# A change to a kernel

A Trainium2 kernel in Tile for eight cores. Each change is traced through the code before it is run; then its result is given, and at the end why.

## The inputs

From the reference program:

~~~python
kernel_name = 'mk_adaln_d1_jaxref_r4_b24731'
~~~

The reference program's inputs, by name, type and shape, before any split over the cores:

~~~text
L0_attn_x: bfloat16 [1, 4096, 256]
L0_attn_Wq: bfloat16 [256, 256]
L0_attn_Wk: bfloat16 [256, 256]
L0_attn_Wv: bfloat16 [256, 256]
L0_attn_Wg: bfloat16 [256, 256]
L0_attn_Wgk1: bfloat16 [256, 16]
L0_attn_Wgk2: bfloat16 [16, 256]
L0_attn_bgk2: bfloat16 [256]
L0_attn_gamma: bfloat16 [256]
L0_attn_beta: bfloat16 [256]
L0_attn_Wout: bfloat16 [256, 256]
L0_ffn_W1: bfloat16 [8, 256, 1024]
L0_ffn_b1: bfloat16 [8, 1024]
L0_ffn_W2: bfloat16 [8, 1024, 256]
L0_ffn_b2: bfloat16 [8, 256]
L0_ffn_Wr: bfloat16 [256, 8]
L0_ffn_br: bfloat16 [8]
L0_c: bfloat16 [1, 256]
L0_wmod: bfloat16 [256, 1536]
~~~

## The kernel

This version passes the check below.

~~~python
import numpy as np
import ml_dtypes
from contextlib import ExitStack
import concourse.bass as bass
import concourse.tile as tile
from concourse import mybir
from concourse.libnrt import PhysicalAddress
from concourse.replica_groups import get_dma_mask_from_physical, logical_to_physical_core_id
F32 = mybir.dt.float32
BF = mybir.dt.bfloat16
ACT = mybir.ActivationFunctionType
ALU = mybir.AluOpType
NPBF = ml_dtypes.bfloat16
GROUPS = [list(range(8))]
NOSYNC = mybir.DependencyInfo(mybir.DependencyClass.NoSync, mybir.DependencyReason.DATA)
SYNC = mybir.DependencyInfo(mybir.DependencyClass.Sync, mybir.DependencyReason.DATA)
CAP = 192
WIN = 128
def input_shard_spec():
    return {"L0_attn_x": (None, ("core_a", "core_b", "hbm"), None)}
def _consts():
    i = np.arange(128)
    ident = np.eye(128)
    causal = (i[:, None] <= i[None, :]).astype(np.float32)
    tri_mid = (causal - 0.5) * (-1.0 / 16)
    strict = (i[:, None] < i[None, :]).astype(np.float32)
    same = (i[:, None] // 16 == i[None, :] // 16).astype(np.float32)
    blk = (i[:, None] // 16 == np.arange(8)[None, :]).astype(np.float32)
    par = ((i[:, None] // 16) % 2 == np.arange(2)[None, :]).astype(np.float32)
    vmask = (i[:, None] % 16 == np.arange(16)[None, :]).astype(np.float32)
    coef = np.zeros((4, 12), np.float32)
    for c in range(4):
        for n in range(1, 4):
            coef[c, n - 1] = float(c == n)
        for n in range(4):
            coef[c, 3 + n] = 1.0 if c < n else (0.5 if c == n else 0.0)
            coef[c, 7 + n] = 0.5 if c == n else 0.0
        coef[c, 11] = 1.0
    coef = np.broadcast_to((coef * (-1.0 / 16)).reshape(1, 48), (128, 48))
    iota = np.broadcast_to(np.arange(1, CAP + 1)[None, :], (128, CAP))
    up = (np.arange(4)[:, None] // 2 + np.arange(8)[None, :]) % 2 == 0
    sgn = np.broadcast_to(np.where(up, 1.0, -1.0).reshape(1, 32), (128, 32))
    off = np.broadcast_to(np.where(up, 1.0, float(CAP)).reshape(1, 32), (128, 32))
    slots = np.stack([i + 1, np.where(i < 64, i + 129, i - 63), i + 65], axis=1)
    a = np.concatenate([ident, tri_mid, same, blk, par, vmask, coef], axis=1)
    b = np.concatenate([causal, strict, np.ones((128, 128)), iota, sgn, off, slots], axis=1)
    return a, b
def _rank_table():
    t = np.zeros((8, 2), np.float32)
    t[1:, 0] = 1.0
    return t
def kernel(tc: tile.TileContext, ins: dict, outs: list) -> None:
    nc = tc.nc
    out = outs[0]
    x_d = ins["L0_attn_x"]
    T = x_d.shape[1]
    NT = T // 128
    V, S, G, P, Y = nc.vector, nc.scalar, nc.gpsimd, nc.tensor, nc.sync
    ca_np, cb_np = _consts()
    NA, NB = ca_np.shape[1], cb_np.shape[1]
    csta_d = nc.inline_tensor(ca_np.astype(NPBF), name="k_consts_a")
    cstb_d = nc.inline_tensor(cb_np.astype(NPBF), name="k_consts_b")
    rank_d = nc.inline_tensor(_rank_table(), name="k_rank")
    pid_y = nc.sync.partition_id()
    pid_v = nc.vector.partition_id()
    state = {"pre": None, "since": []}
    def preload(name):
        p = S.preload_act_table_set(name)
        for i in state["since"]:
            tc.add_manual_dep(p.ins, i.ins.name, NOSYNC, reason="table order")
        if state["pre"] is not None:
            tc.add_manual_dep(p.ins, state["pre"].ins.name, NOSYNC, reason="table order")
        state["pre"], state["since"] = p, []
    def act(*a, **k):
        i = S.activation(*a, **k)
        tc.add_manual_dep(i.ins, state["pre"].ins.name, NOSYNC, reason="table order")
        state["since"].append(i)
        return i
    with ExitStack() as es:
        sb = es.enter_context(tc.sbuf_pool(name="sb", bufs=1))
        wk = es.enter_context(tc.sbuf_pool(name="wk", bufs=2))
        ps = es.enter_context(tc.psum_pool(name="ps", bufs=1))
        def pt(shape, dt, name, tag, bufs):
            return ps.tile(shape, dt, name=name, tag=tag, bufs=bufs)
        tr = lambda shape, dt, name: pt(shape, dt, name, "tr", 2)
        mm = lambda shape, dt, name: pt(shape, dt, name, "mm", 2)
        sct = lambda shape, dt, name: pt(shape, dt, name, "sc", 2)
        acct = lambda shape, dt, name: pt(shape, dt, name, "acc", 2)
        preload("natural_log_exp_and_others")
        kview = lambda n: ins[n][:].rearrange("(k p) n -> p k n", p=128)
        x_sb = sb.tile([128, NT, 256], BF, name="x_sb")
        xv = x_d[0].rearrange("(j p) d -> p j d", p=128)
        Y.dma_start(out=x_sb[:, 0:2, :], in_=xv[:, 0:2, :])
        csta = sb.tile([128, NA], BF, name="csta")
        c_sb = sb.tile([128, 2], BF, name="c_sb")
        S.dma_start(out=c_sb[:], in_=ins["L0_c"][0].rearrange("(k p) -> p k", p=128))
        S.dma_start(out=csta[:], in_=csta_d[:, :])
        Y.dma_start(out=x_sb[:, 2:4, :], in_=xv[:, 2:4, :])
        wmod = sb.tile([128, 2, 1536], BF, name="wmod")
        wm_v = ins["L0_wmod"][:].rearrange("(k p) n -> p k n", p=128)
        Y.dma_start(out=wmod[:, :, 0:512], in_=wm_v[:, :, 0:512])
        wgk1 = sb.tile([128, 2, 16], BF, name="wgk1")
        S.dma_start(out=wgk1[:], in_=kview("L0_attn_Wgk1"))
        wgk2 = sb.tile([17, 256], BF, name="wgk2")
        G.dma_start(out=wgk2[0:16, :], in_=ins["L0_attn_Wgk2"][:, :])
        G.dma_start(out=wgk2[16:17, :], in_=ins["L0_attn_bgk2"][:].unsqueeze(0))
        wq = sb.tile([128, 2, 256], BF, name="wq")
        wkv = sb.tile([128, 2, 512], BF, name="wkv", tag="r_wkv")
        wg = sb.tile([128, 2, 256], BF, name="wg")
        wo = sb.tile([128, 2, 256], BF, name="wo")
        Y.dma_start(out=wkv[:, :, 0:256], in_=kview("L0_attn_Wk"))
        Y.dma_start(out=wkv[:, :, 256:512], in_=kview("L0_attn_Wv"))
        Y.dma_start(out=wq[:], in_=kview("L0_attn_Wq"))
        rank_sb = sb.tile([128, 2], F32, name="rank_sb")
        Y.dma_start(out=rank_sb[:], in_=rank_d[bass.ds(pid_y, 1), :].broadcast_to([128, 2]))
        cstb = sb.tile([128, NB], BF, name="cstb")
        Y.dma_start(out=cstb[:], in_=cstb_d[:, :])
        Y.dma_start(out=wmod[:, :, 512:1536], in_=wm_v[:, :, 512:1536])
        Y.dma_start(out=wg[:], in_=kview("L0_attn_Wg"))
        Y.dma_start(out=wo[:], in_=kview("L0_attn_Wout"))
        rows = sb.tile([68, 128], BF, name="rows")
        Y.dma_start(out=rows[64:66, :], in_=ins["L0_attn_gamma"][:].rearrange("(k p) -> k p", p=128))
        Y.dma_start(out=rows[66:68, :], in_=ins["L0_attn_beta"][:].rearrange("(k p) -> k p", p=128))
        Y.dma_start(out=rows[0:64, :], in_=ins["L0_ffn_b1"][:].rearrange("e (b p) -> (e b) p", p=128))
        wr = sb.tile([128, 2, 8], BF, name="wr")
        Y.dma_start(out=wr[:], in_=kview("L0_ffn_Wr"))
        br = sb.tile([1, 8], BF, name="br")
        Y.dma_start(out=br[:], in_=ins["L0_ffn_br"][:].unsqueeze(0))
        b2 = sb.tile([8, 256], BF, name="b2")
        Y.dma_start(out=b2[:], in_=ins["L0_ffn_b2"][:, :])
        w1 = [sb.tile([128, 2, 1024], BF, name=f"w1_{e}") for e in range(8)]
        w2 = [sb.tile([128, 8, 256], BF, name=f"w2_{e}") for e in range(8)]
        def load_expert(e):
            a = Y.dma_start(out=w1[e][:], in_=ins["L0_ffn_W1"][e].rearrange("(k p) n -> p k n", p=128))
            b = Y.dma_start(out=w2[e][:], in_=ins["L0_ffn_W2"][e].rearrange("(b p) n -> p b n", p=128))
            return a, b
        EARLY = 1
        for e in range(EARLY):
            load_expert(e)
        o0 = 0
        def cut(t, n):
            nonlocal o0
            o0 += n
            return t[:, o0 - n : o0]
        ident = cut(csta, 128)
        tri_mid = cut(csta, 128)
        same = cut(csta, 128)
        blk = cut(csta, 8)
        par_b = cut(csta, 2)
        vmask = cut(csta, 16)
        coef = cut(csta, 48)
        o0 = 0
        causal = cut(cstb, 128)
        strict = cut(cstb, 128)
        onesm = cut(cstb, 128)
        iota = cut(cstb, CAP)
        sgn = cut(cstb, 32)
        off = cut(cstb, 32)
        slots = cut(cstb, 3)
        ENG = mybir.EngineType
        es.enter_context(manual := ExitStack())
        manual.enter_context(tc.manual_schedule(engines={ENG.PE, ENG.DVE, ENG.Activation, ENG.Pool}))
        warm = sb.tile([128, 512], BF, name="warm")
        V.memset(warm[:], 0.0)
        eps = sb.tile([128, 1], F32, name="eps")
        V.memset(eps[:], 1e-5)
        ones = sb.tile([1, 128], BF, name="ones")
        V.memset(ones[:], 1.0)
        z1T = sb.tile([17, T], BF, name="z1T")
        G.memset(z1T[:], 1.0)
        R = sb.tile([128, 2, 13, 16], BF, name="R")
        G.memset(R[:], 0.0)
        st_in = sb.tile([128, 264], F32, name="st_in")
        G.memset(st_in[:], 0.0)
        lt = sb.tile([128, NT, 32], F32, name="lt")
        G.memset(lt[:], 0.0)
        onesf = sb.tile([128, 128], F32, name="onesf")
        G.memset(onesf[:], 1.0)
        Pms = [sb.tile([128, NT, 2, CAP], BF, name=f"Pm{i}") for i in range(2)]
        for t in Pms:
            G.memset(t[:], 0.0)
        wps = acct([128, 512], F32, "wps")
        def spin(n, w=512):
            for i in range(n):
                P.matmul(wps[:, 0:w], warm[:, 0:128], warm[:, 0:w], start=True, stop=True)
        spin(10)
        def stats(xin, mv):
            st = wk.tile([128, 6], F32, name="st", bufs=4)
            V.bn_stats(st[:], xin)
            V.bn_aggr(mv, st[:])
        def rstd(var, rs):
            act(rs, var, ACT.Ln, bias=eps[:])
            act(rs, rs, ACT.Exp, scale=-0.5)
        mv1 = sb.tile([128, NT, 2], F32, name="mv1")
        rs1 = sb.tile([128, NT], F32, name="rs1")
        sc = sb.tile([128, 2], F32, name="sc")
        act(sc[:], c_sb[:], ACT.Exp, scale=-1.0)
        st1 = sb.tile([128, NT, 6], F32, name="st1")
        V.bn_stats(st1[:, 0, :], x_sb[:, 0, :])
        V.bn_stats(st1[:, 1, :], x_sb[:, 1, :])
        V.bn_stats(st1[:, 2, :], x_sb[:, 2, :])
        V.tensor_scalar(sc[:], sc[:], 1.0, None, ALU.add)
        V.bn_stats(st1[:, 3, :], x_sb[:, 3, :])
        V.reciprocal(sc[:], sc[:])
        for j in range(NT):
            V.bn_aggr(mv1[:, j, :], st1[:, j, :])
        scb = sb.tile([128, 2], BF, name="scb")
        V.tensor_tensor(scb[:], sc[:], c_sb[:], ALU.mult)
        rstd(mv1[:, :, 1], rs1[:])
        preload("softplus")
        xn = sb.tile([128, NT, 256], BF, name="xn", tag="r_xn")
        def ln_apply(j):
            V.tensor_scalar(xn[:, j, :], x_sb[:, j, :], mv1[:, j, 0:1], rs1[:, j : j + 1], ALU.subtract, ALU.mult)
        def mod_mm(offs):
            mp = tr([128, 2 * len(offs)], F32, "mp")
            for vi, o_ in enumerate(offs):
                for b in range(2):
                    for k in range(2):
                        P.matmul(mp[:, vi * 2 + b : vi * 2 + b + 1], wmod[:, k, o_ + b * 128 : o_ + b * 128 + 128],
                                 scb[:, k : k + 1], start=(k == 0), stop=(k == 1))
            return mp
        def tpose(g):
            tp = [tag([128, 2, 128], BF, "tp") for tag in (tr, sct)]
            for i in range(2):
                for k in range(2):
                    P.transpose(tp[k][:, i, :], xn[:, 2 * g + i, k * 128 : k * 128 + 128], ident)
            return tp
        mp = mod_mm((0, 256))
        hT = sb.tile([128, 2, T], BF, name="hT", tag="r_hT")
        m1 = sb.tile([128, 4], F32, name="m1")
        def h_evac(g, tp):
            ts = slice(g * 256, g * 256 + 256)
            V.tensor_scalar(hT[:, 0, ts], tp[0][:].rearrange("p i t -> p (i t)"), m1[:, 2:3], m1[:, 0:1], ALU.mult, ALU.add)
            S.activation(hT[:, 1, ts], tp[1][:].rearrange("p i t -> p (i t)"), ACT.Identity, scale=m1[:, 3:4], bias=m1[:, 1:2])
        def z1(g):
            ts = slice(g * 256, g * 256 + 256)
            z1p = mm([16, 256], F32, "z1p")
            for k in (0, 1):
                P.matmul(z1p[:], wgk1[:, k, :], hT[:, k, ts], start=(k == 0), stop=(k == 1))
            V.tensor_copy(z1T[0:16, ts], z1p[:])
        def z2(g):
            zp = sct([128, 2, 256], F32, "zp")
            for i in range(2):
                P.matmul(zp[:, i, :], z1T[:, (g * 2 + i) * 128 : (g * 2 + i + 1) * 128], wgk2[:], start=True, stop=True)
            return zp
        def kv_proj(g, w0, tag):
            kp = tag([128, 2, 256], F32, "kp")
            for i in range(2):
                j = g * 2 + i
                for k in range(2):
                    P.matmul(kp[:, i, :], hT[:, k, j * 128 : j * 128 + 128], wkv[:, k, w0 : w0 + 256], start=(k == 0), stop=(k == 1))
            return kp
        spin(2)
        tps = []
        for j in range(NT):
            ln_apply(j)
            if j % 2 == 1:
                tps.append(tpose(j // 2))
                spin(1, 384)
            if j == 0:
                V.tensor_copy(m1[:, 0:2], mp[:, 0:2])
                V.tensor_scalar(m1[:, 2:4], mp[:, 2:4], 1.0, None, ALU.add)
        for g in range(2):
            h_evac(g, tps[g])
        for g in range(2):
            z1(g)
            spin(1, 256)
        sp = sb.tile([128, NT, 256], BF, name="sp", tag="r_sp")
        zp0 = z2(0)
        act(sp[:, 0:2, :], zp0[:], ACT.Softplus, scale=-1.0)
        zp1 = z2(1)
        act(sp[:, 2:4, :], zp1[:], ACT.Softplus, scale=-1.0)
        preload("natural_log_exp_and_others")
        kp0 = kv_proj(0, 0, mm)
        k_sb = sb.tile([128, NT, 256], BF, name="k_sb", tag="r_k_sb")
        par = sb.tile([128, 2], F32, name="par")
        V.tensor_copy(par[:], par_b)
        vmf = sb.tile([128, 16], F32, name="vmf")
        V.tensor_copy(vmf[:], vmask)
        V.tensor_copy(k_sb[:, 0:2, :], kp0[:])
        Ep = sb.tile([128, NT, 256], F32, name="Ep")
        vb = sb.tile([128, NT, 256], BF, name="vb", tag="r_vb")
        def cum(g):
            gp = sct([128, 2, 256], F32, "gp")
            for i in range(2):
                P.matmul(gp[:, i, :], tri_mid, sp[:, g * 2 + i, :], start=True, stop=True)
            return gp
        kp1 = kv_proj(1, 0, mm)
        V.tensor_copy(k_sb[:, 2:4, :], kp1[:])
        gp0 = cum(0)
        gp1 = cum(1)
        tcol = tr([128, 2, 12], F32, "tcol")
        for b in range(2):
            for j in range(NT):
                P.matmul(tcol[:, b, :], sp[:, j, b * 128 : b * 128 + 128], coef[:, j * 12 : j * 12 + 12],
                         start=(j == 0), stop=(j == NT - 1))
        vp0 = kv_proj(0, 256, acct)
        vp1 = kv_proj(1, 256, acct)
        ecol = sb.tile([128, 2, 12], F32, name="ecol")
        act(ecol[:], tcol[:], ACT.Exp)
        Em0 = wk.tile([128, 2, 256], F32, name="Em")
        act(Em0[:], gp0[:], ACT.Exp, scale=-1.0)
        Em1 = wk.tile([128, 2, 256], F32, name="Em")
        act(Em1[:], gp1[:], ACT.Exp, scale=-1.0)
        G.tensor_tensor(R[:, :, 1:13, :], ecol[:].unsqueeze(3).broadcast_to([128, 2, 12, 16]),
                        vmf[:].unsqueeze(1).unsqueeze(1).broadcast_to([128, 2, 12, 16]), ALU.mult)
        V.scalar_tensor_tensor(vb[:, 0:2, :], Em0[:], 1e30, vp0[:], ALU.min, ALU.mult)
        V.scalar_tensor_tensor(vb[:, 2:4, :], Em1[:], 1e30, vp1[:], ALU.min, ALU.mult)
        kT = sb.tile([128, 2, T], BF, name="kT", tag="r_kT")
        qT = sb.tile([128, 2, T], BF, name="qT", tag="r_qT")
        qE = sb.tile([128, 2, NT, 2, 128], BF, name="qE")
        def kq_proj(w_ap, dst):
            kp2 = mm([128, T], F32, "kp2")
            for k in range(2):
                P.matmul(kp2[:], w_ap(k), hT[:, k, :], start=(k == 0), stop=(k == 1))
            S.copy(dst, kp2[:])
        kq_proj(lambda k: wkv[:, k, 0:128], kT[:, 0, :])
        kq_proj(lambda k: wq[:, k, 0:128], qT[:, 0, :])
        Dc = tr([128, 2, 13, 16], F32, "Dc")
        kvp = tr([128, NT, 2, 2, 16], F32, "kvp")
        for j in range(NT):
            if j == 2:
                P.matmul(Dc[:].rearrange("p b c v -> p (b c v)"), same, R[:].rearrange("p b c v -> p (b c v)"), start=True, stop=True)
            for b in range(2):
                for qd in range(4):
                    c0 = b * 128 + qd * 32
                    P.matmul(kvp[qd * 32 : qd * 32 + 32, j, b].rearrange("p a v -> p (a v)"), k_sb[:, j, c0 : c0 + 32],
                             vb[:, j, c0 : c0 + 32], start=True, stop=True)
        Ds = sb.tile([128, 2, 13, 16], F32, name="Ds")
        S.copy(Ds[:], Dc[:])
        act(Ep[:, 0:2, :], gp0[:], ACT.Exp)
        act(Ep[:, 2:4, :], gp1[:], ACT.Exp)
        kq_proj(lambda k: wkv[:, k, 128:256], kT[:, 1, :])
        kq_proj(lambda k: wq[:, k, 128:256], qT[:, 1, :])
        mp2 = mod_mm((768, 1024, 512, 1280))
        gpps = []
        for b in range(2):
            gpp = mm([128, T], F32, "gpp")
            for k in range(2):
                P.matmul(gpp[:], wg[:, k, b * 128 : b * 128 + 128], hT[:, k, :], start=(k == 0), stop=(k == 1))
            gpps.append(gpp)
        pay = sb.tile([128, 64], F32, name="pay")
        kve = sb.tile([128, NT, 2, 16], F32, name="kve")
        V.tensor_scalar(kve[:], kvp[:, :, :, 0, :], par[:, 0:1], None, ALU.mult)
        d0 = sb.tile([128, 2, 16, NT], F32, name="d0")
        V.tensor_copy(d0[:], Ds[:, :, 0:4, :].rearrange("p b c v -> p b v c"))
        kvx = sb.tile([128, NT, 2, 16], F32, name="kvx")
        V.scalar_tensor_tensor(kvx[:], kvp[:, :, :, 1, :], par[:, 1:2], kve[:], ALU.mult, ALU.add)
        V.tensor_scalar(pay[:, 32:64].rearrange("p (b v) -> p b v", b=2), Ds[:, :, 12, :], rank_sb[:, 0:1], None, ALU.mult)
        d1 = sb.tile([128, 2, 16, NT], F32, name="d1")
        V.tensor_tensor(d1[:], kvx[:].rearrange("p j b v -> p b v j"), Ds[:, :, 8:12, :].rearrange("p b c v -> p b v c"), ALU.mult)
        pre = sb.tile([128, 2, 16, NT], F32, name="pre")
        V.tensor_tensor_scan(pre[:].rearrange("p b v c -> p (b v c)"), d0[:].rearrange("p b v c -> p (b v c)"),
                             d1[:].rearrange("p b v c -> p (b v c)"), 0.0, ALU.mult, ALU.add)
        V.tensor_copy(pay[:, 0:32].rearrange("p (b v) -> p b v", b=2), pre[:, :, :, NT - 1])
        every = sb.tile([128, 8, 64], F32, name="every")
        with tc.collective(replica_groups=GROUPS, shared_outs=[every[:]], sems=1) as cc:
            (recv,) = cc.sems
            inc = cc.remote_dma_broadcast_einops(every[:], pay[:], remote_sem=recv, repeat="R p f -> S p R f")
            cc.wait_inc(recv, inc, acquire=[every[:]])
        lt_i = V.tensor_tensor(lt[:, 1:NT, :].rearrange("p c (b v) -> p b v c", b=2), pre[:, :, :, 0 : NT - 1],
                               Ds[:, :, 9:12, :].rearrange("p b c v -> p b v c"), ALU.mult)
        for e in range(EARLY, 8):
            for d in load_expert(e):
                tc.add_manual_dep(d.ins, lt_i.ins.name, SYNC, reason="weights after the state exchange")
        for b in range(2):
            qv = qT[:, b, :].rearrange("p (j t) -> p j t", t=128)
            for a in range(2):
                V.tensor_scalar(qE[:, b, :, a, :], qv, par[:, a : a + 1], None, ALU.mult)
        A = sb.tile([128, NT, 4, 4, 128], BF, name="A", tag="big")
        ops = [acct([128, 2, 256], F32, f"op{g}") for g in range(NT // 2)]
        def score(j, qd):
            r0 = qd * 32
            sps = (mm if qd % 2 == 1 else sct)([128, 2, 2, 128], F32, "sps")
            for b in range(2):
                P.matmul(sps[:, b].rearrange("p a t -> p (a t)"), kT[r0 : r0 + 32, b, j * 128 : j * 128 + 128],
                         qE[r0 : r0 + 32, b, j, :, :].rearrange("p a t -> p (a t)"), start=True, stop=True)
            sv = sps[:].rearrange("p b a t -> p (b a) t")
            if qd % 2 == 1:
                raw = wk.tile([128, 4, 128], BF, name="raw", bufs=3)
                S.copy(raw[:], sv)
                G.affine_select(A[:, j, qd], raw[:], [[0, 4], [1, 128]], ALU.is_ge, 0.0, base=0, channel_multiplier=-1)
            else:
                V.tensor_tensor(A[:, j, qd], sv, causal.unsqueeze(1).broadcast_to([128, 4, 128]), ALU.mult)
        def av(j):
            for qd in range(4):
                for b in range(2):
                    for a in range(2):
                        h = b * 8 + qd * 2 + a
                        P.matmul(ops[j // 2][:, j % 2, h * 16 : h * 16 + 16], A[:, j, qd, b * 2 + a, :], vb[:, j, h * 16 : h * 16 + 16],
                                 start=(j % 2 == 0 and qd == 0 and b == 0 and a == 0), stop=False, skip_group_check=True)
        ths, gbf = [], []
        th2 = sb.tile([128, 2, T], BF, name="th2")
        for b in range(2):
            th = th2[:, b, :]
            act(th, gpps[b][:], ACT.Exp, scale=-1.0)
            gc = wk.tile([128, T], BF, name="gc")
            S.copy(gc[:], gpps[b][:])
            ths.append(th)
            gbf.append(gc)
        m2 = sb.tile([128, 8], F32, name="m2")
        V.tensor_copy(m2[:], mp2[:])
        V.tensor_scalar(m2[:, 2:4], m2[:, 2:4], 1.0, None, ALU.add)
        wrf = sb.tile([128, 2, 8], F32, name="wrf")
        wr2 = sb.tile([128, 2, 2, 8], BF, name="wr2")
        for k in range(2):
            G.tensor_scalar(wrf[:, k, :], wr[:, k, :], m2[:, 2 + k : 3 + k], None, ALU.mult)
        G.tensor_copy(wr2[:, 0], wrf[:])
        G.tensor_tensor(wr2[:, 1], wrf[:], wr2[:, 0], ALU.subtract)
        sbc = sb.tile([128, 2, 2], BF, name="sbc")
        G.tensor_copy(sbc[:, 0, :], m2[:, 0:2])
        G.tensor_tensor(sbc[:, 1, :], m2[:, 0:2], sbc[:, 0, :], ALU.subtract)
        score(0, 0)
        score(0, 1)
        g1 = sb.tile([128, 4], F32, name="g1")
        V.tensor_scalar(g1[:], m2[:, 4:8], 0.0, 2.0, ALU.is_ge, ALU.mult)
        gq = sb.tile([128, 4], F32, name="gq")
        V.scalar_tensor_tensor(gq[:], m2[:, 4:8], -1.0, m2[:, 4:8], ALU.mult, ALU.max)
        V.tensor_scalar(gq[:], gq[:], 0.25, None, ALU.max)
        score(0, 2)
        score(0, 3)
        V.scalar_tensor_tensor(g1[:], g1[:], -1.0, gq[:], ALU.add, ALU.mult)
        ghl = sb.tile([128, 2, 4], BF, name="ghl")
        V.tensor_copy(ghl[:, 0, :], g1[:])
        V.tensor_tensor(ghl[:, 1, :], g1[:], ghl[:, 0, :], ALU.subtract)
        score(1, 0)
        score(1, 1)
        evt = sb.tile([128, 64, 8], F32, name="evt")
        V.tensor_copy(evt[:], every[:].rearrange("p r c -> p c r"))
        ef = evt[:].rearrange("p c r -> p (c r)")
        V.tensor_scalar(th2[:], th2[:], 1e30, None, ALU.min)
        thl = sb.tile([128, 2, T], F32, name="thl")
        act(thl[:], th2[:], ACT.Ln, bias=1.0)
        V.tensor_tensor_scan(st_in[:, 1:257], ef[:, 256:512], ef[:, 0:256], 0.0, ALU.mult, ALU.add)
        score(1, 2)
        score(1, 3)
        sS = sb.tile([128, 32], F32, name="sS")
        V.tensor_scalar(sS[:].unsqueeze(2), st_in[:, 0:256].rearrange("p (v r) -> p v r", r=8)[:, :, bass.ds(pid_v, 1)],
                        rank_sb[:, 0:1], None, ALU.mult)
        gbp = tr([128, 512], F32, "gbp")
        for i in range(4):
            for h in range(2):
                P.matmul(gbp[:, i * 128 : i * 128 + 128], ghl[:, h, i : i + 1].broadcast_to([128, 128]), ident, start=(h == 0), stop=(h == 1))
        gab = sb.tile([128, 2, 256], F32, name="gab")
        S.copy(gab[:].rearrange("p i f -> p (i f)"), gbp[:])
        gb_b = gab[:, 1, :]
        av(0)
        cols = sb.tile([128, 68], F32, name="cols")
        cp = tr([128, 68], BF, "cp")
        P.transpose(cp[:], rows[:], ident[0:68, 0:68])
        score(2, 0)
        score(2, 1)
        sd = sb.tile([128, NT, 32], F32, name="sd")
        V.tensor_tensor(sd[:].rearrange("p c (b v) -> p c b v", b=2), Ds[:, :, 4:8, :].rearrange("p b c v -> p c b v"),
                        sS[:].rearrange("p (b v) -> p b v", b=2).unsqueeze(1).broadcast_to([128, NT, 2, 16]), ALU.mult)
        V.tensor_copy(cols[:], cp[:])
        sdb = sb.tile([128, NT, 32], BF, name="sdb")
        V.tensor_tensor(sdb[:], sd[:], lt[:], ALU.add)
        Sm = sb.tile([128, NT, 2, 8, 16], BF, name="Sm")
        def expand():
            V.tensor_tensor(Sm[:].rearrange("p j b h v -> p (j b) h v"), sdb[:].rearrange("p j (b v) -> p (j b) v", b=2).unsqueeze(2).broadcast_to([128, NT * 2, 8, 16]),
                            blk.unsqueeze(1).unsqueeze(3).broadcast_to([128, NT * 2, 8, 16]), ALU.mult)
        wga = sb.tile([128, 2, 256], BF, name="wga")
        for k in range(2):
            G.tensor_tensor(wga[:, k, :], wo[:, k, :], gab[:, 0, :], ALU.mult)
        score(2, 2)
        score(2, 3)
        av(1)
        expand()
        sg = sb.tile([128, 2, T], BF, name="sg")
        sigs = []
        for b in range(2):
            sig = wk.tile([128, T], BF, name="sig")
            act(sig[:], thl[:, b, :], ACT.Exp, scale=-1.0)
            sigs.append(sig)
        V.tensor_tensor(sg[:, 0, :], sigs[0][:], gbf[0][:], ALU.mult)
        V.tensor_tensor(sg[:, 1, :], sigs[1][:], gbf[1][:], ALU.mult)
        wos = sb.tile([128, 2, 256], BF, name="wos")
        wob = sb.tile([128, 2, 256], BF, name="wob")
        for k in range(2):
            V.tensor_scalar(wos[:, k, :], wga[:, k, :], cols[:, 64 + k : 65 + k], None, ALU.mult)
            V.tensor_scalar(wob[:, k, :], wga[:, k, :], cols[:, 66 + k : 67 + k], None, ALU.mult)
        x2 = sb.tile([128, NT, 256], F32, name="x2")
        xn2 = sb.tile([128, NT, 256], BF, name="xn2")
        scs = sb.tile([128, NT, 8], F32, name="scs")
        mx = sb.tile([128, NT, 8], F32, name="mx")
        M = sb.tile([128, NT, 8], BF, name="M")
        Msg = sb.tile([128, NT, 8], BF, name="Msg")
        mv2 = sb.tile([128, NT, 2, 2], F32, name="mv2")
        rs2 = sb.tile([128, NT, 2], F32, name="rs2")
        nm2 = sb.tile([128, NT], F32, name="nm2")
        C = [dict() for _ in range(NT)]
        def s_state(j):
            for b in range(2):
                for a in range(2):
                    P.matmul(ops[j // 2][:, j % 2, b * 128 : b * 128 + 128], qE[:, b, j, a, :],
                             Sm[:, j, b].rearrange("p h v -> p (h v)"), start=False, stop=(j % 2 == 1 and b == 1 and a == 1),
                             skip_group_check=True)
        def s_o(j):
            o = wk.tile([128, 256], F32, name="o")
            V.scalar_tensor_tensor(o[:], Ep[:, j, :], 1e30, ops[j // 2][:, j % 2, :], ALU.min, ALU.mult)
            C[j]["o"] = o
            stats(o[:], mv2[:, j, 0, :])
            rstd(mv2[:, j, 0, 1:2], rs2[:, j, 0:1])
        def s_on(j):
            on = wk.tile([128, 256], BF, name="on")
            V.tensor_scalar(on[:], C[j]["o"][:], mv2[:, j, 0, 0:1], rs2[:, j, 0:1], ALU.subtract, ALU.mult)
            op2 = tr([128, 2, 128], BF, "op2")
            for k in range(2):
                P.transpose(op2[:, k, :], on[:, k * 128 : k * 128 + 128], ident)
            C[j]["op2"] = op2
        def s_y(j):
            pr = (mm if j % 2 == 0 else sct)([128, 256], F32, "pr")
            P.matmul(pr[:], ident, x_sb[:, j, :], start=True, stop=False)
            for k in range(2):
                P.matmul(pr[:], sg[:, k, j * 128 : j * 128 + 128], wob[:, k, :], start=False, stop=False)
            yT = wk.tile([128, 2, 128], BF, name="yT")
            V.tensor_tensor(yT[:], C[j]["op2"][:], sg[:, :, j * 128 : j * 128 + 128], ALU.mult)
            for k in range(2):
                P.matmul(pr[:], yT[:, k, :], wos[:, k, :], start=False, stop=(k == 1))
            C[j]["pr"] = pr
        def s_st2(j):
            stats(C[j]["pr"][:], mv2[:, j, 1, :])
            rstd(mv2[:, j, 1, 1:2], rs2[:, j, 1:2])
        def s_xn2(j):
            V.tensor_scalar(xn2[:, j, :], C[j]["pr"][:], mv2[:, j, 1, 0:1], rs2[:, j, 1:2], ALU.subtract, ALU.mult)
            hp2 = tr([128, 2, 128], BF, "hp2")
            for k in range(2):
                P.transpose(hp2[:, k, :], xn2[:, j, k * 128 : k * 128 + 128], ident)
            C[j]["hp2"] = hp2
        def s_rt(j):
            x2T = wk.tile([128, 2, 128], BF, name="x2T")
            S.copy(x2T[:], C[j]["hp2"][:])
            scp = tr([128, 8], F32, "scp")
            for i in range(2):
                for k in range(2):
                    P.matmul(scp[:], x2T[:, k, :], wr2[:, i, k, :], start=(i == 0 and k == 0), stop=False)
            for i in range(2):
                P.matmul(scp[:], ones[:], brf[:, i, :], start=False, stop=(i == 1))
            C[j]["scp"] = scp
        def s_m(j):
            V.max(mx[:, j, :], C[j]["scp"][:])
            V.tensor_copy(scs[:, j, :], C[j]["scp"][:])
        def router_bias():
            brp = tr([1, 8], F32, "brp")
            for k in range(2):
                for i in range(2):
                    P.matmul(brp[:], sbc[:, i, k : k + 1], wr[:, k, :], start=(k == 0 and i == 0), stop=False)
            P.matmul(brp[:], ones[:, 0:1], br[:], start=False, stop=True)
            V.tensor_copy(brf[:, 0, :], brp[:])
            V.tensor_tensor(brf[:, 1, :], brp[:], brf[:, 0, :], ALU.subtract)
        brf = sb.tile([1, 2, 8], BF, name="brf")
        s_state(0)
        s_state(1)
        s_o(0)
        score(3, 0)
        score(3, 1)
        s_o(1)
        score(3, 2)
        score(3, 3)
        router_bias()
        av(2)
        s_state(2)
        av(3)
        s_state(3)
        s_on(0)
        s_on(1)
        s_o(2)
        s_y(0)
        s_o(3)
        s_y(1)
        s_st2(0)
        s_st2(1)
        s_on(2)
        s_xn2(0)
        s_y(2)
        s_on(3)
        s_xn2(1)
        s_y(3)
        s_rt(0)
        s_st2(2)
        s_rt(1)
        s_m(0)
        s_st2(3)
        s_xn2(2)
        s_m(1)
        s_rt(2)
        s_xn2(3)
        s_rt(3)
        preload("gelu_apprx_tanh_and_others")
        s_m(2)
        s_m(3)
        for j in range(NT):
            S.copy(x2[:, j, :], C[j]["pr"][:])
        b2g = sb.tile([8, 256], BF, name="b2g")
        G.tensor_tensor(b2g[:], b2[:], gab[0:8, 1, :], ALU.mult)
        V.tensor_tensor(M[:], scs[:], mx[:, :, 1:2].broadcast_to([128, NT, 8]), ALU.is_ge)
        V.tensor_tensor(Msg[:], M[:], sgn.rearrange("p (j e) -> p j e", j=NT), ALU.mult)
        tot = tr([128, 4, 8], F32, "tot")
        P.matmul(tot[:, 0:2, :], strict, M[:, 2:4, :], start=True, stop=False, skip_group_check=True)
        P.matmul(tot[:, 1, :], onesm, M[:, 2, :], start=False, stop=False, skip_group_check=True)
        for j in range(2):
            P.matmul(tot[:, 0:2, :], onesm, M[:, j : j + 1, :].broadcast_to([128, 2, 8]), start=False, stop=False, skip_group_check=True)
        pos = tr([128, NT, 8], F32, "pos")
        pf = pos[:].rearrange("p j e -> p (j e)")
        P.matmul(pf, strict, Msg[:].rearrange("p j e -> p (j e)"), start=True, stop=False, skip_group_check=True)
        P.matmul(pf, ident, off, start=False, stop=False, skip_group_check=True)
        for h in range(2):
            P.matmul(pos[:, 2 * h + 1, :], onesm, Msg[:, 2 * h, :], start=False, stop=(h == 1), skip_group_check=True)
        Mv = sb.tile([128, NT, 8], F32, name="Mv")
        G.tensor_copy(Mv[:, 0:2, :], M[:, 0:2, :])
        V.scalar_tensor_tensor(Mv[:, 2:4, :], tot[:, 0:2, :], float(CAP), M[:, 2:4, :], ALU.is_lt, ALU.mult)
        q1 = sb.tile([128, NT, 8], F32, name="q1")
        V.tensor_tensor(q1[:], pos[:], Mv[:], ALU.mult)
        def win(j, a):
            o_ = 0 if (j // 2 + a) % 2 == 0 else CAP - WIN
            return slice(o_, o_ + WIN)
        def build(pr_, a, eng=V):
            for j in range(NT):
                e = pr_ * 2 + a
                eng.tensor_scalar(Pms[pr_ % 2][:, j, a, win(j, a)], iota[:, win(j, a)], q1[:, j, e : e + 1], None, ALU.is_equal)
        rowt = [[sb.tile([128, 2, T], BF, name=f"row{v}{p}", tag="r_" + t) for p, t in enumerate(tags)]
                for v, tags in enumerate((("xn", "sp", "k_sb", "hT"), ("kT", "qT", "vb", "wkv")))]
        dr = es.enter_context(tc.tile_pool(name="dr", bufs=1, space=bass.MemoryType.DRAM))
        row_d = [dr.tile([8, T], BF, name=f"row_d{v}") for v in range(2)]
        def spread(v, rT):
            Y.dma_start(out=row_d[v][:], in_=rT)
            for p in range(4):
                Y.dma_start(out=rowt[v][p][:], in_=row_d[v][2 * p : 2 * p + 2, :].unsqueeze(0).broadcast_to([128, 2, T]))
        hgs, hids, PTs, ys = {}, {}, {}, {}
        def gather(pr_, a):
            hgp = tr([128, 2, CAP], F32, "hgp")
            for k in range(2):
                for j in range(NT):
                    P.matmul(hgp[:, k, win(j, a)], xn2[:, j, k * 128 : k * 128 + 128], Pms[pr_ % 2][:, j, a, win(j, a)],
                             start=(j == 0), stop=(j == NT - 1), skip_group_check=True)
            hg = wk.tile([128, 2, CAP], BF, name="hg", bufs=3)
            V.tensor_scalar(hg[:, 0, :], hgp[:, 0, :], m2[:, 2:3], m2[:, 0:1], ALU.mult, ALU.add)
            if pr_ == 0:
                S.activation(hg[:, 1, :], hgp[:, 1, :], ACT.Identity, scale=m2[:, 3:4], bias=m2[:, 1:2])
            else:
                V.tensor_scalar(hg[:, 1, :], hgp[:, 1, :], m2[:, 3:4], m2[:, 1:2], ALU.mult, ALU.add)
            hgs[pr_ * 2 + a] = hg
        def up(e, b):
            if b == 0:
                hids[e] = wk.tile([128, 8, CAP], BF, name="hid", bufs=4)
            hg, hid = hgs[e], hids[e]
            hp = mm([128, 2, CAP], F32, "hp")
            for i in range(2):
                for k in range(2):
                    P.matmul(hp[:, i, :], w1[e][:, k, (b + i) * 128 : (b + i + 1) * 128], hg[:, k, :], start=(k == 0), stop=(k == 1))
            for i in range(2):
                act(hid[:, b + i, :], hp[:, i, :], ACT.Gelu_apprx_tanh, bias=cols[:, e * 8 + b + i : e * 8 + b + i + 1])
        def rows_of(s):
            return range(2, 4) if s == 1 else range(NT)
        def ptrans(pr_, s):
            PT = wk.tile([128, NT * 128], BF, name="PT", bufs=4)
            for p0, p1, a in ([(0, 64, 0), (64, 128, 1)] if s == 1 else [(0, 128, s // 2)]):
                t = slice(rows_of(s)[0] * 128, T)
                V.scalar_tensor_tensor(PT[p0:p1, t], rowt[0][pr_][p0:p1, a, t], slotf[p0:p1, s : s + 1],
                                       rowt[1][pr_][p0:p1, a, t], ALU.is_equal, ALU.mult)
            PTs[s] = PT[:].rearrange("p (j t) -> p j t", j=NT)
        def down(pr_, s):
            e0 = pr_ * 2
            yp = sct([128, 256], F32, "yp")
            if s == 1:
                for a in range(2):
                    for b in range(8):
                        P.matmul(yp[a * 64 : a * 64 + 64, :], hids[e0 + a][:, b, 128 - a * 128 : 192 - a * 128], w2[e0 + a][:, b, :],
                                 start=(b == 0), stop=(b == 7))
            else:
                a, c0 = (0, 0) if s == 0 else (1, 64)
                for b in range(8):
                    P.matmul(yp[:], hids[e0 + a][:, b, c0 : c0 + 128], w2[e0 + a][:, b, :], start=(b == 0), stop=(b == 7))
            y = wk.tile([128, 256], BF, name="y", bufs=3)
            V.tensor_tensor(y[:], yp[:], gb_b, ALU.mult)
            ys[s] = y
        def scatter(pr_, s):
            for j in rows_of(s):
                last = pr_ == 3 and ((j < 2 and s == 2) or (j >= 2 and s == 1))
                P.matmul(accs[j // 2][:, j % 2, :], PTs[s][:, j, :], ys[s][:], start=False, stop=last, skip_group_check=True)
        q1b = sb.tile([128, NT, 8], BF, name="q1b")
        V.tensor_copy(q1b[:], q1[:])
        build(0, 0, V)
        qTp = sct([8, NT, 128], BF, "qTp")
        for j in range(NT):
            P.transpose(qTp[:, j, :], q1b[:, j, :], ident)
        gather(0, 0)
        qTs = sb.tile([8, NT, 128], BF, name="qTs")
        V.tensor_copy(qTs[:], qTp[:])
        spread(0, qTs[:].rearrange("e j t -> e (j t)"))
        build(1, 0, G)
        build(0, 1, V)
        dlt = sb.tile([128, NT, 1], F32, name="dlt")
        V.tensor_tensor(dlt[:], mx[:, :, 0:1], mx[:, :, 1:2], ALU.subtract)
        act(dlt[:], dlt[:], ACT.Tanh, scale=0.5)
        up(0, 0)
        gather(0, 1)
        build(1, 1, G)
        top1 = sb.tile([128, NT, 8], F32, name="top1")
        V.tensor_tensor(top1[:], scs[:], mx[:, :, 0:1].broadcast_to([128, NT, 8]), ALU.is_ge)
        wA = sb.tile([128, NT, 2], F32, name="wA")
        V.tensor_scalar(wA[:, :, 0:1], dlt[:], 0.5, 0.5, ALU.mult, ALU.add)
        V.tensor_scalar(wA[:, :, 1:2], dlt[:], -0.5, 0.5, ALU.mult, ALU.add)
        up(0, 2)
        w_t = sb.tile([128, NT, 8], F32, name="w_t")
        V.tensor_tensor(w_t[:], M[:], top1[:], ALU.subtract)
        V.tensor_tensor(top1[:], top1[:], wA[:, :, 0:1].broadcast_to([128, NT, 8]), ALU.mult)
        V.tensor_tensor(w_t[:], w_t[:], wA[:, :, 1:2].broadcast_to([128, NT, 8]), ALU.mult)
        wbf = sb.tile([128, NT, 8], BF, name="wbf")
        V.tensor_tensor(wbf[:], w_t[:], top1[:], ALU.add)
        up(0, 4)
        wTp = sct([8, NT, 128], BF, "wTp")
        for j in range(NT):
            P.transpose(wTp[:, j, :], wbf[:, j, :], ident)
        wT = sb.tile([8, NT, 128], BF, name="wT")
        V.tensor_copy(wT[:], wTp[:])
        spread(1, wT[:].rearrange("e j t -> e (j t)"))
        slotf = sb.tile([128, 3], F32, name="slotf")
        V.tensor_copy(slotf[:], slots)
        up(0, 6)
        up(1, 0)
        accs = [acct([128, 2, 256], F32, f"acc{i}") for i in range(2)]
        fin = sb.tile([128, NT, 256], BF, name="fin")
        up(1, 2)
        for j in range(NT):
            P.matmul(accs[j // 2][:, j % 2, :], wT[:, j, :], b2g[:], start=(j % 2 == 0), stop=False, skip_group_check=True)
        gather(1, 0)
        up(1, 4)
        up(1, 6)
        gather(1, 1)
        for pr_ in range(4):
            e1 = pr_ * 2 + 2
            U = (lambda i: up(e1 + i // 4, (i % 4) * 2)) if pr_ < 3 else (lambda i: None)
            more = pr_ < 2
            U(0)
            down(pr_, 0)
            ptrans(pr_, 0)
            U(1)
            if more:
                build(pr_ + 2, 0)
            U(2)
            ptrans(pr_, 2)
            down(pr_, 2)
            U(3)
            ptrans(pr_, 1)
            scatter(pr_, 0)
            if more:
                gather(pr_ + 2, 0)
                build(pr_ + 2, 1)
            U(4)
            scatter(pr_, 2)
            U(5)
            down(pr_, 1)
            U(6)
            if more:
                gather(pr_ + 2, 1)
            U(7)
            scatter(pr_, 1)
        manual.close()
        for i in range(2):
            V.tensor_tensor(fin[:, i * 2 : i * 2 + 2, :], accs[i][:], x2[:, i * 2 : i * 2 + 2, :], ALU.add)
        allb = sb.tile([128, 2, 7, 512], BF, name="allf", tag="big")
        allf = [allb[:, h] for h in range(2)]
        ov = out[0].rearrange("(r j p) d -> p r j d", p=128, j=NT)
        with tc.collective(replica_groups=GROUPS, shared_outs=[allb[:]], sems=2) as cc:
            for arm in tc.SwitchCoreId([mybir.EngineType.Pool, mybir.EngineType.SP], n=128):
                rank = arm.logical % 8
                base = arm.logical - rank
                if rank == 0:
                    cc.wait_entry_barrier(synchronizes=[allb[:]])
                    dst = arm.pa.phys
                    got = sum(bin(get_dma_mask_from_physical(logical_to_physical_core_id(base + r, arm.node_id_4), dst)).count("1")
                              for r in range(1, 8))
                    for h in range(2):
                        Y.dma_start(out=ov[:, 0, h * 2 : h * 2 + 2, :], in_=fin[:, h * 2 : h * 2 + 2, :])
                        cc.wait_inc(cc.sems[h], got, acquire=[allf[h]])
                        for r in range(7):
                            Y.dma_start(out=ov[:, r + 1, h * 2 : h * 2 + 2, :],
                                        in_=allf[h][:, r, :].rearrange("p (j d) -> p j d", d=256))
                else:
                    dst = logical_to_physical_core_id(base, arm.node_id_4)
                    pa = PhysicalAddress.from_phys(dst, node_id=arm.node_id_4)
                    for h in range(2):
                        cc.remote_dma(allf[h][:, rank - 1, :], fin[:, h * 2 : h * 2 + 2, :].rearrange("p j d -> p (j d)"),
                                      remote_sem=cc.sems[h], pid=pa.pnc, routing_id=pa.rid,
                                      dma_engine_mask=get_dma_mask_from_physical(arm.pa.phys, dst))
~~~

## The check

Each version is built for the chip and then run in the instruction-level simulator with its race detector on. The run must end, and the outputs must be finite and agree with the reference within bounds. A version can fail by a data race, a semaphore race, a deadlock, NaN or inf, wrong values, a read of memory that it has not written, or a refusal by the build. The simulator fills memory that was never written with NaN and refuses most reads of bytes that still belong to an earlier tile. Tile gives a tile its slot at its first write; tiles of one tag take their slots in the order in which the code first writes them, while other ready work may be reordered; a deadlock over slots is found when the kernel is built.

## Change 1, to the kernel above

~~~diff
--- before.py
+++ after.py
@@ -376,7 +376,7 @@
                 P.matmul(sps[:, b].rearrange("p a t -> p (a t)"), kT[r0 : r0 + 32, b, j * 128 : j * 128 + 128],
                          qE[r0 : r0 + 32, b, j, :, :].rearrange("p a t -> p (a t)"), start=True, stop=True)
             sv = sps[:].rearrange("p b a t -> p (b a) t")
-            if qd % 2 == 1:
+            if qd % 2 == 1 or (j, qd) == (3, 0):
                 raw = wk.tile([128, 4, 128], BF, name="raw", bufs=3)
                 S.copy(raw[:], sv)
                 G.affine_select(A[:, j, qd], raw[:], [[0, 4], [1, 128]], ALU.is_ge, 0.0, base=0, channel_multiplier=-1)
@@ -456,30 +456,23 @@
         V.tensor_copy(cols[:], cp[:])
         sdb = sb.tile([128, NT, 32], BF, name="sdb")
         V.tensor_tensor(sdb[:], sd[:], lt[:], ALU.add)
-        Sm = sb.tile([128, NT, 2, 8, 16], BF, name="Sm")
-        def expand():
-            V.tensor_tensor(Sm[:].rearrange("p j b h v -> p (j b) h v"), sdb[:].rearrange("p j (b v) -> p (j b) v", b=2).unsqueeze(2).broadcast_to([128, NT * 2, 8, 16]),
-                            blk.unsqueeze(1).unsqueeze(3).broadcast_to([128, NT * 2, 8, 16]), ALU.mult)
         wga = sb.tile([128, 2, 256], BF, name="wga")
         for k in range(2):
             G.tensor_tensor(wga[:, k, :], wo[:, k, :], gab[:, 0, :], ALU.mult)
         score(2, 2)
         score(2, 3)
         av(1)
-        expand()
         sg = sb.tile([128, 2, T], BF, name="sg")
         sigs = []
         for b in range(2):
             sig = wk.tile([128, T], BF, name="sig")
             act(sig[:], thl[:, b, :], ACT.Exp, scale=-1.0)
             sigs.append(sig)
-        V.tensor_tensor(sg[:, 0, :], sigs[0][:], gbf[0][:], ALU.mult)
-        V.tensor_tensor(sg[:, 1, :], sigs[1][:], gbf[1][:], ALU.mult)
         wos = sb.tile([128, 2, 256], BF, name="wos")
         wob = sb.tile([128, 2, 256], BF, name="wob")
         for k in range(2):
-            V.tensor_scalar(wos[:, k, :], wga[:, k, :], cols[:, 64 + k : 65 + k], None, ALU.mult)
-            V.tensor_scalar(wob[:, k, :], wga[:, k, :], cols[:, 66 + k : 67 + k], None, ALU.mult)
+            S.activation(wos[:, k, :], wga[:, k, :], ACT.Copy, scale=cols[:, 64 + k : 65 + k])
+            S.activation(wob[:, k, :], wga[:, k, :], ACT.Copy, scale=cols[:, 66 + k : 67 + k])
         x2 = sb.tile([128, NT, 256], F32, name="x2")
         xn2 = sb.tile([128, NT, 256], BF, name="xn2")
         scs = sb.tile([128, NT, 8], F32, name="scs")
@@ -491,11 +484,13 @@
         nm2 = sb.tile([128, NT], F32, name="nm2")
         C = [dict() for _ in range(NT)]
         def s_state(j):
-            for b in range(2):
-                for a in range(2):
-                    P.matmul(ops[j // 2][:, j % 2, b * 128 : b * 128 + 128], qE[:, b, j, a, :],
-                             Sm[:, j, b].rearrange("p h v -> p (h v)"), start=False, stop=(j % 2 == 1 and b == 1 and a == 1),
-                             skip_group_check=True)
+            for qd in range(4):
+                r = slice(qd * 32, qd * 32 + 32)
+                for b in range(2):
+                    for a in range(2):
+                        h = b * 8 + qd * 2 + a
+                        P.matmul(ops[j // 2][:, j % 2, h * 16 : h * 16 + 16], qE[r, b, j, a, :], sdb[r, j, b * 16 : b * 16 + 16],
+                                 start=False, stop=(j % 2 == 1 and qd == 3 and b == 1 and a == 1), skip_group_check=True)
         def s_o(j):
             o = wk.tile([128, 256], F32, name="o")
             V.scalar_tensor_tensor(o[:], Ep[:, j, :], 1e30, ops[j // 2][:, j % 2, :], ALU.min, ALU.mult)
@@ -552,18 +547,20 @@
         brf = sb.tile([1, 2, 8], BF, name="brf")
         s_state(0)
         s_state(1)
-        s_o(0)
         score(3, 0)
         score(3, 1)
-        s_o(1)
+        s_o(0)
         score(3, 2)
         score(3, 3)
+        s_o(1)
         router_bias()
         av(2)
         s_state(2)
         av(3)
         s_state(3)
         s_on(0)
+        V.tensor_tensor(sg[:, 0, :], sigs[0][:], gbf[0][:], ALU.mult)
+        V.tensor_tensor(sg[:, 1, :], sigs[1][:], gbf[1][:], ALU.mult)
         s_on(1)
         s_o(2)
         s_y(0)
~~~

### Trace

1. Hunks in order.
- `score`: (3,0) now takes the `raw` / `affine_select` arm. It touches tag `raw` (3 slots), ACT and Pool.
- `Sm` and `expand()` are removed.
- The two `sg` multiplies move from after the `sig` exps to after `s_on(0)`.
- `wos` / `wob` move from VectorE to `S.activation(..., ACT.Copy, scale=cols[...])`.
- `s_state`: four K=128 matmuls of 128 columns per j become sixteen K=32 matmuls of 16 columns. They read `qE[r, b, j, a, :]` and `sdb[r, j, ...]` and write bank `ops[j // 2]`.
- `s_o(0)` and `s_o(1)` each move two scores later.

2. `score(3, 0)`. The raw sequence is (0,1), (0,3), (1,1), (1,3), (2,1), (2,3), (3,0), (3,1), (3,3). The seventh entry takes the slot of (1,3), whose `affine_select` is earlier on Pool. The eighth waits for (2,1) and the ninth for (2,3), also earlier. The PSUM tile still comes from `sct`, because that choice uses `qd % 2`. The select keeps t - p >= 0, which matches `causal` (i <= t). `A[:, 3, 0]` is written before `av(3)` reads it. Nothing here waits on something later.

3. `wos` / `wob` on ACT. Input `wga` is bf16 SBUF and the scale is a [128,1] fp32 column of `cols`. By the Trainium skill's ScalarE page, scale may be a per-partition pointer and copy is a filler function in every table set, so the call lacking `act()`'s table dependency matters little; ACT is also in the manual schedule. Who writes the inputs? `V.tensor_copy(cols[:], cp[:])` and the two `G.tensor_tensor(wga[:, k, :], ...)` both precede in text, and Pool's wait is only on `gab`, an earlier ACT copy. There is no cycle. Columns 64..67 of `cols` hold gamma and beta as before.

4. `sg` moved. `sig` has two slots and two tiles, as does `gc`, and neither tag is allocated again, so a later read cannot be overtaken. First readers of `sg` are in `s_y(0)`, which is issued after `s_on(0)`, both `sg` writes, `s_on(1)` and `s_o(2)`. The write still comes first.

5. `s_o` moved. Tag `o` has two slots: `s_o(0)` and `s_o(1)` take them, and `s_o(2)` reuses slot 0 after `s_on(0)` read it. ACT order becomes raw(3,0), raw(3,1), rstd 0, raw(3,3), rstd 1. PE needs (3,2)'s `sct` slot from (2,2), read by VectorE earlier. `router_bias` takes a `tr` slot freed by `gbp` or `cp` readers. No wait points forward.

6. Are the new `s_state` values right? `qE[:, b, j, a]` is qT masked by `par`, nonzero where (p // 16) % 2 == a. For qd=0, a=0 the live rows are 0..15, head `b*8`. For qd=1, a=1 the rows are 48..63 and h = b*8+3, with 48 // 16 = 3. For qd=3, a=1, b=1 the rows are 112..127 and h = 15, columns 240..255. The old form multiplied `sdb` by `blk` so that column group hh saw only rows hh*16..hh*16+15. The sums agree. `sdb` was written before `s_state(0)`; no reader of `Sm` remains.

7. Flags. `ops[0]` gets its only `start=True` in `av(0)` at qd=b=a=0, clearing the whole 2 KiB bank; all later writes accumulate or first-write per column. `s_state(2)` comes after `av(2)`'s start. `stop` lands at j odd, qd=3, b=1, a=1, the last call. Operand legality: both bf16, both starting at partition 0/32/64/96, K=32, M=128, N=16. `score` already uses that row placement, so the build has no visible reason to object.

8. Can sixteen such matmuls share one bank? For j=0: qd=0 issues four matmuls on row tile 0, with outputs at columns 0, 16, 128, 144. The next issue is qd=1 on row tile 32, at columns 32, 48, 160, 176. Then tile 64, then tile 96, at columns up to 224 and 240. All sixteen outputs cover partitions 0..127 of the single 2 KiB bank of `ops[0]`; `s_state(1)` follows, again starting at row tile 0 in that bank.

9. What orders the fourth matmul of qd=0 against the first of qd=1? Both are on PE, so only queue order stands between them. By the Trainium skill's TensorE page, matmuls in distinct row groups run concurrently, starting about 4 ns apart, though they finish in issue order. The PSUM page states that different row tiles may not access one bank at the same time, that software must synchronise them, and that such writes into one bank × quadrant raised the collision error at 4 or more fp32 columns. Here there are 16. Disjoint columns do not help, since the hazard is per bank × quadrant.

10. Does another line separate them? The loop has no wait, no evacuation and no other instruction between qd values. Dependency tracking of two TensorE instructions in one tensor yields queue order only. Comparison with `score`: its row tiles go to separate `sct` / `mm` tiles by `qd`, one bank each, and a bank is reused only after its reader. `kvp` uses column tiles in different quadrants, and the `down` s==1 case does too. The old `s_state` used all 128 rows. So printed code never before put adjacent, different row tiles in one bank. The open point is whether the race check models this pair; the Trainium skill does not say.

11. Weighing. Values, slots, order and engine legality all close. The unclosed access is row tile qd+1 writing `ops[j // 2]` while row tile qd is still in flight, first at `s_state(0)` from qd=0 to qd=1, and repeating three times per j; from `s_state(0)` to `s_state(1)` row tile 0 follows row tile 96 in `ops[0]` in the same way. It lies on every schedule, because PE order is fixed. The forecast is a PSUM bank conflict reported as a race, with a pass as the alternative if PE writes are taken as ordered by their queue.

Verdict before the run: it fails with a data race (chance of passing: 36 in 100).

### Result

The version failed with a data race.

~~~text
concourse.bass_interp.WorkerRaceCondition: Worker process crashed during simulation: 1 (exit code 1), 2 (exit code 1), 3 (exit code 1), 4 (exit code 1), 5 (exit code 1), 6 (exit code 1), 7 (exit code 1), 8 (exit code 1)
Worker 1 raised bass_rust.PsumBankConflict: PSUM bank conflict (core 0): PE WRITE(op0_448) and the earlier PE WRITE(op0_448) both use PSUM bank 1, partitions 0-31, and nothing orders them: the earlier instruction is PE instruction #396 and engine PE is only synchronized with PE instructions through #344. PSUM collision: two Tensor Engine matmuls from different row tiles (stationary operands at SBUF partitions 0 and 32, tiling mode 32x128) write the same PSUM bank quadrant (partitions 0-127 and 0-127) without ordering. The PE array runs different row tiles of one tiling mode concurrently; on tr [cut]
Prior Instruction I-624 :  PE Matmult out=[dt.float32@op0_448_set+144:[[512, 128], [1, 16]]] in=[dt.bfloat16@sdb_569_set+16:[[128, 32], [1, 16]], dt.bfloat16@qE_330_set+1152:[[2048, 32], [1, 128]]] start_tensor_calc=False stop_tensor_calc=False tile_size=(32, 128) tile_position=(0, 0) ldweights=False  layer=timed_kernel
Current Instruction I-625 :  PE Matmult out=[dt.float32@op0_448_set+32:[[512, 128], [1, 16]]] in=[dt.bfloat16@sdb_569_set+4096:[[128, 32], [1, 16]], dt.bfloat16@qE_330_set+65536:[[2048, 32], [1, 128]]] start_tensor_calc=False stop_tensor_calc=False tile_size=(32, 128) tile_position=(32, 0) ldweights=False  layer=timed_kernel
Prior Instruction Traceback:
File "kernel.py", line 548, in kernel
s_state(0)
File "kernel.py", line 492, in s_state
P.matmul(ops[j // 2][:, j % 2, h * 16 : h * 16 + 16], qE[r, b, j, a, :], sdb[r, j, b * 16 : b * 16 + 16],
~~~

## Trying a fix

Step 9 found this: I-624 is qd=0's last matmul, tile_position (0, 0), offset 144; I-625 is qd=1's first, (32, 0), offset 32, both in bank 1. The repair needs full-row matmuls, hence `Sm` again, with its mask multiply on Pool so that VectorE stays relieved.

~~~diff
--- before.py
+++ after.py
@@ -463,4 +463,7 @@
         score(2, 3)
         av(1)
+        Sm = sb.tile([128, NT, 2, 8, 16], BF, name="Sm")
+        G.tensor_tensor(Sm[:].rearrange("p j b h v -> p (j b) h v"), sdb[:].rearrange("p j (b v) -> p (j b) v", b=2).unsqueeze(2).broadcast_to([128, NT * 2, 8, 16]),
+                        blk.unsqueeze(1).unsqueeze(3).broadcast_to([128, NT * 2, 8, 16]), ALU.mult)
         sg = sb.tile([128, 2, T], BF, name="sg")
         sigs = []
@@ -485,11 +488,9 @@
         C = [dict() for _ in range(NT)]
         def s_state(j):
-            for qd in range(4):
-                r = slice(qd * 32, qd * 32 + 32)
-                for b in range(2):
-                    for a in range(2):
-                        h = b * 8 + qd * 2 + a
-                        P.matmul(ops[j // 2][:, j % 2, h * 16 : h * 16 + 16], qE[r, b, j, a, :], sdb[r, j, b * 16 : b * 16 + 16],
-                                 start=False, stop=(j % 2 == 1 and qd == 3 and b == 1 and a == 1), skip_group_check=True)
+            for b in range(2):
+                for a in range(2):
+                    P.matmul(ops[j // 2][:, j % 2, b * 128 : b * 128 + 128], qE[:, b, j, a, :],
+                             Sm[:, j, b].rearrange("p h v -> p (h v)"), start=False, stop=(j % 2 == 1 and b == 1 and a == 1),
+                             skip_group_check=True)
         def s_o(j):
             o = wk.tile([128, 256], F32, name="o")
~~~

Every `s_state` matmul again spans all 128 rows, so no two row tiles meet in an `ops` bank. `Sm` costs 2 KiB per partition, as in the passing kernel, and its 0/1 mask product is exact. Pool reads `sdb`, written earlier by VectorE, and touches no PSUM; no wait points forward. The remaining risk is a second fault in the moved `sg`, `s_o`, score or ACT lines, whose orders close in the trace. Chance of passing: 90 in 100.

The patched version passed the check.

The pass confirms that full-row matmuls cure the fault; the patched version was not run on a chip. "The repair needs full-row matmuls" is too strong: one bank per row tile, or an order between the tiles, would also meet the rule, though neither was run. The patch gives up the 32-row slices and the removal of `Sm`, whose multiply moves to Pool. The kept hunks passed together, and no run tested one alone.

## Why change 1 failed

The deciding rule is the one that step 9 cites and the message states: different row tiles of one tiling mode run concurrently and may not write one bank × quadrant unordered. Before the change each `s_state` matmul used all 128 rows, so its queue order was enough.

A chip is exposed too: the PSUM page that step 9 cites gives a measured error 1004 for such pairs at 4 or more fp32 columns, and these write 16. This kernel itself was not run on one.

The trace in hindsight. The forecast was right. Steps 8 and 9 decided it and hold: step 8 lists the outputs of the pair that the message names, and step 9 gives the concurrency of row tiles.

One detail of step 3 is false: Pool's `wga` multiplies wait not only on `gab` but also on the load of `wo`, which is issued much earlier and closes no cycle. The message settles step 10's open point: the detector does model this pair. Step 10's claim of queue order only agrees with the message's "nothing orders them". The patched version keeps the hunks of steps 2 to 5 and passed, which bears out their closures together in the simulator.

To carry over. When matmuls contract over row slices narrower than 128 rows, check whether slices in different row tiles of one tiling mode write the same PSUM bank and quadrant with only queue order between them; disjoint columns do not make that safe.
